# A change to a kernel

A Trainium2 kernel in raw Bass. Each change is traced through the code before it is run; then its result is given, and at the end why.

## The inputs

From the reference program:

~~~python
kernel_name = 'mk_macaron_d1_jaxref_r4_fe6fb5'
~~~

The reference program's inputs, by name, type and shape:

~~~text
L0_attn_u: float32 [2, 1024, 512]
L0_attn_W_in: float32 [2320, 512]
L0_attn_conv_w: float32 [1280, 1, 4]
L0_attn_conv_b: float32 [1280]
L0_attn_dt_bias: float32 [16]
L0_attn_A_log: float32 [16]
L0_attn_D: float32 [16]
L0_attn_norm_w: float32 [1024]
L0_attn_W_out: float32 [512, 1024]
L0_ffn_W_router: float32 [512, 8]
L0_ffn_We_gate: float32 [8, 512, 352]
L0_ffn_We_up: float32 [8, 512, 352]
L0_ffn_We_down: float32 [8, 352, 512]
L0_ffn_Ws_gate: float32 [512, 704]
L0_ffn_Ws_up: float32 [512, 704]
L0_ffn_Ws_down: float32 [704, 512]
~~~

## The kernel

This version passes the check below. Parts that the changes do not touch are left out, as marked.

~~~python
import concourse.bass as bass
from concourse import mybir
P = 128
D = 512
KD = D // P
TOK = 2048
NT = TOK // P
NB = 4
TB = NT // NB
BATCH = 2
BPB = NB // BATCH
TPB = NT // BATCH
NE = 8
FE = 352
NS = 2
NX = NE + NS
TOPK = 2
TS = 2 * P
NTL = (TOPK * TOK + NE * (TS - 1)) // TS
SJ = NS * NB // 2
JOBS = SJ + NTL + SJ
SETS = NS + NTL + NS
FCH = [(0, 128), (128, 128), (256, 96)]
NF = len(FCH)
HEADS = 16
HD = 64
DI = HEADS * HD
KI = DI // P
NCH = 10
TAPS = 4
WU = 256
NWU = 9
HG = 4
GH = HEADS // HG
EPS = 1e-5
ROUTE = 0.5
DECAY_FLOOR = -120.0
MASKED = -30000.0
HALVES = [(0, 0), (0, 1), (1, 0)]
LOG1P = [1.0 / (2 * k + 1) for k in range(1, 9)]
PLAN = ("ffn", "mixer", "ffn")
class Chain:
    def __init__(self, eng, sem):
        self.eng, self.sem, self.count, self.turn = eng, sem, 0, 0
    def mark(self, ins):
        ins.then_inc(self.sem, 1)
        self.count += 1
    def join(self):
        self.eng.wait_ge(self.sem, self.turn + self.count)
    def step(self, ins):
        self.mark(ins)
        self.join()
    def enter(self, i, per_turn):
        self.turn, self.start, self.per_turn = i * per_turn, self.count, per_turn
    def leave(self, turns):
        assert self.count - self.start == self.per_turn, self.count - self.start
        self.count += (turns - 1) * self.per_turn
        self.turn = 0
def program(nc, x, w_router, w_gate, w_up, w_down, w_in, w_dt, conv, heads, norm_w, w_out, out):
    routed_x = nc.dram_tensor("routed_x", (NTL * TS, D), mybir.dt.float32, kind="Internal").ap()
    routed_y = nc.dram_tensor("routed_y", (NTL * TS, D), mybir.dt.float32, kind="Internal").ap()
    F, R, B16, U32 = mybir.dt.float32, mybir.dt.float32r, mybir.dt.bfloat16, mybir.dt.uint32
    ACT, ALU, AX = mybir.ActivationFunctionType, mybir.AluOpType, mybir.AxisListType
    def sb(name, shape, dt=F):
        return nc.alloc_sbuf_tensor(name, shape, dt)
    def sem(name):
        return nc.alloc_semaphore(name)
    def each(ap, n):
        return ap.rearrange("p (a o) -> p a o", o=1).broadcast_to([P, ap.shape[1], n])
    def some(ap, n):
        return ap.rearrange("p (o a) -> p o a", o=1).broadcast_to([P, n, ap.shape[1]])
    X = sb("X", [P, NT, D])
    ident = sb("ident", [P, P])
    iota = sb("iota", [P, 24])
    stats = sb("stats", [P, NT, 6])
# ... lines 76 to 86 left out
    r_val = sb("r_val", [P, TOPK, NT])
    r_exp = sb("r_exp", [P, TOPK, NT])
    r_sum = sb("r_sum", [P, NT, NE], B16)
    r_cnt = sb("r_cnt", [P, NE])
    r_end = sb("r_end", [P, 2, 4 + NE])
    r_til = sb("r_til", [P, 4 + NE])
    r_pos = sb("r_pos", [P, TOPK * NT])
    slots = sb("slots", [P, TOPK * NT], U32)
    r_te = sb("r_te", [P, NTL])
    tile_e = sb("tile_e", [P, NTL], U32)
    stri_b = sb("stri_b", [P, P], B16)
    cw = sb("cw", [P, NCH, TAPS + 1])
    hp = sb("hp", [P, 3 * HEADS])
    nw = sb("nw", [P, KI])
    negA = sb("negA", [P, HEADS])
    tri = sb("tri", [P, P])
    tri_b = sb("tri_b", [P, P], B16)
    ones_b = sb("ones_b", [P, P], B16)
    ident_b = sb("ident_b", [P, P], B16)
    mask_b = sb("mask_b", [P, P], B16)
    arena = nc.sbuf_base
    def placer():
        at = [(arena + 63) // 64 * 64]
        def place(name, shape, dt=F):
            size = {F: 4, R: 4, U32: 4, B16: 2}[dt]
            for n in shape[1:]:
                size *= n
            t = nc.alloc_sbuf_tensor_at(name, shape, dt, offset=at[0])
            at[0] += (size + 63) // 64 * 64
            return t
        return place
    ff = placer()
    g_raw = ff("g_raw", [P, KD, FE])
    u_raw = ff("u_raw", [P, KD, FE])
    d_raw = ff("d_raw", [P, NF, D])
    g_hl = ff("g_hl", [P, 2, 2, KD, FE], R)
    u_hl = ff("u_hl", [P, 2, 2, KD, FE], R)
    d_hl = ff("d_hl", [P, 2, 2, NF, D], R)
# ... lines 125 to 127 left out
    XS = 2 * KD * D * 4
# ... lines 129 to 151 left out
    GB = mx("GB", [P, 2 * P])
# ... lines 153 to 163 left out
    S = mx("S", [P, 2, DI])
    L = mx("L", [P, HEADS, P])
# ... lines 166 to 174 left out
    NQ = TB * HEADS
    d_x = mx("d_x", [P, NQ])
    d_e = mx("d_e", [P, NQ])
    d_z = mx("d_z", [P, NQ])
# ... lines 179 to 187 left out
    bank = [nc.alloc_psum_tensor(f"bank{i}", [P, 512], F) for i in range(8)]
# ... lines 189 to 194 left out
    READY = 6
    s_bf = sem("s_bf")
# ... lines 197 to 260 left out
    m_dx = sem("m_dx")
    m_de = sem("m_de")
# ... lines 263 to 279 left out
    m_M = sem("m_M")
# ... lines 281 to 295 left out
    EVEN, ODD = (NTL + 1) // 2, NTL // 2
    PAIRS = [range(t, t + 2) for t in range(TB, NT, 2)]
    def phase_counts(k):
        return PLAN[:k].count("ffn"), PLAN[:k].count("mixer")
    def wait_residual(eng, k):
        nf, nm = phase_counts(k)
        if k and PLAN[k - 1] == "ffn":
            eng.wait_ge(f_acc, nf * 2 * SJ * TB)
            eng.wait_ge(g_add, nf * TOPK * NT)
        elif k:
            eng.wait_ge(m_res, nm * NT)
    def loop_waits(eng, i):
        def after(s, n, each_turn, unit=1):
            if isinstance(n, int) and n <= 0:
                return
            eng.wait_ge(s, (i * each_turn + n) * unit)
        def settle(*sems):
            for s, each_turn in sems:
                eng.wait_ge(s, i * each_turn + each_turn)
        return after, settle
    block = nc.Block()
    with block:
        @block.sync
        def _(sp):
            def load_x(b):
                sp.dma_start(X[:, b * TB:(b + 1) * TB, :], x[:, b * TB:(b + 1) * TB, :]).then_inc(s_x[b], 16)
            load_x(0)
            for dst, src in ((wr, w_router), (cw, conv), (hp, heads), (nw, norm_w)):
                sp.dma_start(dst[:], src).then_inc(s_const, 16)
            load_x(1)
            def ffn(k):
# ... lines 327 to 343 left out
                def rows(j, q):
                    sp.dma_start(xg[:, q], routed_x[bass.ds(j * TS, TS), :].rearrange("(a p) n -> p a n", p=P))\
                        .then_inc(t_xg[q], 16)
# ... lines 347 to 396 left out
        def _(pool):
# ... lines 398 to 422 left out
            def rsqrt_ln(tiles, signal):
                n = tiles.stop - tiles.start
                own.step(pool.tensor_tensor(rstd[:, tiles], rstd[:, tiles], eps[:].broadcast_to([P, n]), ALU.add))
                pool.tensor_tensor(rstd[:, tiles], rstd[:, tiles], mhalf[:, 0:n], ALU.pow).then_inc(signal, 1)
            def ffn(k):
                nf, nm = phase_counts(k)
                g0 = nf * SETS
                def weights(piece, g, parity):
                    raw, hl = ((g_raw, g_hl), (u_raw, u_hl), (d_raw, d_hl))[piece]
                    pool.wait_ge(f_whi, g * 3 + (piece + 1))
                    if piece < 2:
                        pool.tensor_tensor(hl[:, parity, 1], raw[:], hl[:, parity, 0].bitcast(F), ALU.subtract)\
                            .then_inc(f_wlo, 1)
                    else:
                        fw = FE - 2 * P
                        pool.tensor_tensor(hl[:, parity, 1, 0:2], raw[:, 0:2], hl[:, parity, 0, 0:2].bitcast(F),
                                           ALU.subtract)
                        pool.tensor_tensor(hl[0:fw, parity, 1, 2], raw[0:fw, 2], hl[0:fw, parity, 0, 2].bitcast(F),
                                           ALU.subtract).then_inc(f_wlo, 1)
                for b in range(NB):
                    pool.wait_ge(n_var, nf * NB + b + 1)
# ... lines 444 to 473 left out
            def mixer(k):
                for piece in range(4):
                    pool.wait_ge(m_wo_hi, piece + 1)
                    pool.tensor_tensor(wo[:, 1, 2 * piece:2 * piece + 2], zs[:, piece].rearrange("p (k n) -> p k n", k=2),
                                       wo[:, 0, 2 * piece:2 * piece + 2].bitcast(F), ALU.subtract).then_inc(m_wo_lo, 1)
                wait_residual(pool, k)
                zeros3 = zero[:].broadcast_to([P, TAPS - 1])
                def turn(i):
# ... lines 482 to 484 left out
                    def unit_lo(w):
                        after(m_whi, w + 1, BPB * NWU)
                        pool.tensor_tensor(w_hl[:, w % 2, 1], w_raw[:, w % 2], w_hl[:, w % 2, 0].bitcast(F),
                                           ALU.subtract).then_inc(m_wlo, 1)
                    def halos(n, c):
                        after(m_conv, n - 1, BPB * NCH)
                        head = pre[:, c % 2, 0:TAPS - 1]
                        if j == 0:
                            pool.tensor_tensor(head, zeros3, zeros3, ALU.add).then_inc(m_hin, 1)
                        else:
                            after(m_hout, c + 1, NCH * (BPB - 1))
                            pool.tensor_tensor(head, halo[:, c], zeros3, ALU.add).then_inc(m_hin, 1)
                        if j < BPB - 1:
                            after(m_pre, n + 1, BPB * NCH)
                            pool.tensor_tensor(halo[:, c], pre[:, c % 2, D:D + TAPS - 1], zeros3, ALU.add)\
                                .then_inc(m_hout, 1)
                    def rms(n):
                        after(m_sq, n + 1, TPB)
                        it = slice(n % 2, n % 2 + 1)
                        own.step(pool.tensor_tensor(rs[:, it], ssq[:, it], by_di[:], ALU.mult))
                        own.step(pool.tensor_tensor(rs[:, it], rs[:, it], eps[:], ALU.add))
                        pool.tensor_tensor(rs[:, it], rs[:, it], mhalf[:, 0:1], ALU.pow).then_inc(m_rs, 1)
                    unit_lo(0)
                    for j in range(BPB):
# ... lines 509 to 517 left out
                        for q in range(TB):
# ... lines 519 to 526 left out
                            pool.tensor_tensor(S[:, (n + 1) % 2].rearrange("p (h d) -> p h d", d=HD),
                                               S[:, n % 2].rearrange("p (h d) -> p h d", d=HD),
                                               each(dec[:, hq], HD), ALU.mult).then_inc(m_Sd, 1)
                            after(m_xdt, n + 1, TPB)
                            after(m_D, n, TPB)
                            pool.tensor_tensor(xw[:].rearrange("p (h d) -> p h d", d=HD),
                                               xdt[:].rearrange("p (h d) -> p h d", d=HD),
                                               each(wd[:, hq], HD), ALU.mult).then_inc(m_xw, 1)
                            if q >= 1:
                                rms(n - 1)
# ... lines 537 to 540 left out
                            after(m_z, 8 * (j + 1), 8 * BPB)
                            pool.tensor_tensor(y[:, n % 2], y[:, n % 2], zs[:, q], ALU.mult).then_inc(m_yg, 1)
                    rms(TPB - 1)
                    settle((m_C, TPB), (m_S, TPB), (m_conv, BPB * NCH), (m_D, TPB))
# ... lines 545 to 554 left out
        def _(act):
            act.wait_ge(s_const, 4 * 16)
            own = Chain(act, c_act)
            own.step(act.activation(negA[:], hp[:, HEADS:2 * HEADS], ACT.Exp))
            def split_hi(dst, src, signal):
                act.activation(dst, src, ACT.Copy).then_inc(signal, 1)
            def norm_w_out(chunks):
                act.wait_ge(m_wo_raw, 16)
                for c in chunks:
                    w = zs[:, c // 2, c % 2 * D:(c % 2 + 1) * D]
                    act.activation(w, w, ACT.Copy, scale=nw[:, c:c + 1]).then_inc(m_wo_n, 1)
            def ffn(k):
# ... lines 567 to 569 left out
                def weights(piece, g, parity):
                    raw, hl, arrived, n = ((g_raw, g_hl, f_graw, 16), (u_raw, u_hl, f_uraw, 16),
                                           (d_raw, d_hl, f_draw, 32))[piece]
                    act.wait_ge(arrived, (g + 1) * n)
                    if piece < 2:
                        split_hi(hl[:, parity, 0], raw[:], f_whi)
                    else:
                        act.activation(hl[:, parity, 0, 0:2], raw[:, 0:2], ACT.Copy)
                        split_hi(hl[0:FE - 2 * P, parity, 0, 2], raw[0:FE - 2 * P, 2], f_whi)
                def x_copy(t):
                    n = nf * NT + t
                    act.wait_ge(n_tp, n + 1)
                    if t >= 2:
                        act.wait_ge(n_lg, n - 1)
                    act.activation(tmpT[t % 2][:], bank[5 + t % 3][:], ACT.Copy).then_inc(n_cp, 1)
                    if t < 2 * TB:
                        split_hi(xs[t // TB][:, 0, :, t % TB * P:(t % TB + 1) * P],
                                 bank[5 + t % 3][:].rearrange("p (c t) -> p c t", c=KD), b_hi)
                def chunk(job, c, par, width, before):
                    fw = FCH[c][1]
                    v = job * NF + c
                    act.wait_ge(f_gu, v + 1)
                    act.wait_ge(f_hlo, v - 1 + LO0)
                    act.activation(gate[0:fw, par, 0:width], bank[par][0:fw, 0:width], ACT.Silu).then_inc(f_silu, 1)
                    act.wait_ge(f_h, v + 1 + H0)
                    if c == 0 and before:
                        act.wait_ge(*before)
                    split_hi(hT[0:fw, 0, c, 0:width], gate[0:fw, par, 0:width], f_hhi)
                def x_hi(t, bk):
                    act.wait_ge(b_tp, nf * 2 * TB + t - 2 * TB + 1)
                    split_hi(xs[(t // TB + 1) % 2][:, 0, :, t % TB * P:(t % TB + 1) * P],
                             bank[bk][:].rearrange("p (c t) -> p c t", c=KD), b_hi)
                def rows_hi(j, q, banks):
                    for a in range(2):
                        act.wait_ge(t_tp, (j + nf * NTL) * 2 + (a + 1))
                        split_hi(xgT[:, q, 0, :, a * P:(a + 1) * P],
                                 bank[banks[a]][:].rearrange("p (c t) -> p c t", c=KD), t_hi)
                def results(j, q, before):
                    for a in range(2):
                        act.wait_ge(t_dn, (j + nf * NTL) * 2 + (a + 1 + DN0))
                        if a == 0:
                            act.wait_ge(t_st[q], before * 16 + ST0)
                        act.activation(ys[:, q, a], bank[4 + a][:], ACT.Copy).then_inc(t_y, 1)
                    act.wait_ge(t_y, (j + nf * NTL + 1) * 2 + Y0)
                    act.dma_start(routed_y[bass.ds(j * TS, TS), :].rearrange("(a p) n -> p a n", p=P), ys[:, q])\
                        .then_inc(t_st[q], 16)
# ... lines 616 to 620 left out
                for job in range(SJ):
# ... lines 622 to 635 left out
                    if job == 0:
                        act.wait_ge(n_sh, nf + 1)
                        act.activation(r_b[:], r_a[:], ACT.Exp).then_inc(n_ex, 1)
                weights(0, g0 + NS + 1, 1)
                par = (SJ * NF) % 2
# ... lines 641 to 675 left out
            def mixer(k):
# ... lines 677 to 685 left out
                def turn(i):
                    after, settle = loop_waits(act, i)
                    def unit_hi(w):
                        after(m_raw[w % 2], w // 2 + 1, BPB * NWU // 2, unit=16)
                        if w >= 2:
                            jj, u = divmod(w - 2, NWU)
                            if u < 5:
                                after(m_cp, jj * NCH + 2 * u + 2, BPB * NCH)
                            else:
                                after(m_zp, jj * 8 + (u - 5) * 2 + 2, 8 * BPB)
                        split_hi(w_hl[:, w % 2, 0], w_raw[:, w % 2], m_whi)
                    def conv_in(n, c):
                        b = bank[c % 2]
                        after(m_cp, n + 1, BPB * NCH)
                        after(m_conv, n - 1, BPB * NCH)
                        after(m_hout, min(n - 1, NCH), NCH * (BPB - 1))
                        act.activation(pre[:, c % 2, TAPS - 1:], b[:], ACT.Copy).then_inc(m_pre, 1)
                        after(m_xc, n - 1, BPB * NCH)
                        act.activation(acc[:, c % 2], b[:], ACT.Identity, bias=cw[:, c, TAPS:TAPS + 1],
                                       scale=cw[:, c, TAPS - 1:TAPS]).then_inc(m_pre2, 1)
                    def conv_out(n, c):
                        after(m_conv, n + 1, BPB * NCH)
                        act.activation(xc[:, c], acc[:, c % 2], ACT.Silu).then_inc(m_xc, 1)
                    def y_hi(n):
                        for half in range(2):
                            after(m_F, 2 * n + half + 1, 2 * TPB)
                            after(m_out, n, TPB)
                            split_hi(yT[:, 0, 4 * half:4 * half + 4],
                                     bank[6 + half][:].rearrange("p (c t) -> p c t", c=4), m_yhi)
                    def squares(n):
                        after(m_yg, n + 1, TPB)
                        after(m_rs, n - 1, TPB)
                        after(m_sq, n, TPB)
                        act.activation(ysq[:], y[:, n % 2], ACT.Square, accum_out=ssq[:, n % 2:n % 2 + 1]).then_inc(m_sq, 1)
                    unit_hi(0)
                    for j in range(BPB):
                        for u in range(NWU):
                            w = j * NWU + u
                            if w + 1 < BPB * NWU:
                                unit_hi(w + 1)
                            if u < 5:
                                for c in (2 * u, 2 * u + 1):
                                    n = j * NCH + c
                                    conv_in(n, c)
                                    if c == 1:
                                        after(m_D, j * TB, TPB)
                                    if c >= 1:
                                        conv_out(n - 1, c - 1)
                                if u == 0 and j:
                                    y_hi(j * TB - 1)
                                    squares(j * TB - 1)
                                if u == 1:
                                    after(m_dtT, j + 1, BPB)
                                    after(m_yd, j * TB, TPB)
                                    act.activation(dtT, bank[3][0:HEADS, :], ACT.Copy).then_inc(m_dtc, 1)
                                if u == 4:
                                    after(m_dx, j + 1, BPB)
                                    act.activation(d_e[:], d_z[:], ACT.Exp).then_inc(m_de, 1)
                            else:
                                if u == 5:
                                    conv_out(j * NCH + NCH - 1, NCH - 1)
                                    act.wait_ge(m_wo_lo, 4)
                                    after(m_yg, j * TB, TPB)
                                for half in range(2):
                                    n = j * 8 + (u - 5) * 2 + half
                                    after(m_zp, n + 1, 8 * BPB)
                                    act.activation(zs[:, 2 * half:2 * half + 2, (u - 5) * WU:(u - 4) * WU],
                                                   bank[6 + half][:].rearrange("p (q n) -> p q n", q=2),
                                                   ACT.Silu).then_inc(m_z, 1)
                        after(m_cs, j + 1, BPB)
                        after(m_ncs, j + 1, BPB)
                        cs, tot = bank[2][:, NQ:2 * NQ], bank[2][:, 2 * NQ:3 * NQ]
                        act.activation(ecs[:], cs, ACT.Exp)
                        act.activation(dec[:], tot, ACT.Exp)
                        act.activation(wd[:], d_p[:], ACT.Exp).then_inc(m_dec, 1)
                        for q in range(TB):
                            n = j * TB + q
                            for g in range(HG):
                                after(m_B, HG * n + g + 1, HG * TPB)
                                after(m_E, n, TPB)
                                for h in range(g * GH, (g + 1) * GH):
                                    ins = act.activation(L[:, h], bank[g % 2][:, (h % GH) * P:(h % GH + 1) * P], ACT.Exp,
                                                         bias=ncs[:, q * HEADS + h:q * HEADS + h + 1])
                                ins.then_inc(m_L, 1)
                                if g == 0:
                                    after(m_G, n + 1, TPB)
                                    after(m_D, n, TPB)
                                    after(m_M, HG * n, HG * TPB)
                                    act.activation(GB[:], bank[3][:, 0:2 * P], ACT.Copy).then_inc(m_Bt, 1)
                                if g == 1 and q >= 1:
                                    y_hi(n - 1)
                            if q >= 1:
# ... lines 778 to 782 left out
                    settle((m_zp, 8 * BPB), (m_conv, BPB * NCH), (m_hout, NCH * (BPB - 1)), (m_xc, BPB * NCH),
                           (m_yg, TPB), (m_D, TPB), (m_E, TPB), (m_M, HG * TPB), (m_rs, TPB), (m_sq, TPB),
                           (m_out, TPB), (m_yd, TPB))
                for q in range(TB):
# ... lines 787 to 795 left out
        def _(dve):
            own = Chain(dve, c_dve)
            def ln_stats(tiles, places, signal):
                for xt, s in zip(tiles, places):
                    own.mark(dve.bn_stats(stats[:, s, :], xt))
                own.join()
                dve.tensor_copy(spare[:], mhalf[:, 0:1])
                for s in places:
                    own.mark(dve.bn_aggr(mv[:, s, :], stats[:, s, :]))
                own.join()
                dve.tensor_copy(rstd[:, places[0]:places[-1] + 1],
                                mv[:, places[0]:places[-1] + 1, 1:2].rearrange("p t o -> p (t o)")).then_inc(signal, 1)
            def ln_scale(dst, xt, s):
                return dve.tensor_scalar(dst, xt, mv[:, s, 0:1], rstd[:, s:s + 1], ALU.subtract, ALU.mult)
            def lo_half(hl_lo, value, hl_hi, signal):
                dve.tensor_tensor(hl_lo, value, hl_hi.bitcast(F), ALU.subtract).then_inc(signal, 1)
            def ffn(k):
                nf, nm = phase_counts(k)
                j0 = nf * JOBS
                wait_residual(dve, k)
                def block_stats(b):
                    if k == 0:
                        dve.wait_ge(s_x[b], 16)
                    tiles = range(b * TB, (b + 1) * TB)
                    ln_stats([X[:, t, :] for t in tiles], tiles, n_var)
                def block_scale(b):
                    dve.wait_ge(n_rstd, nf * NB + b + 1)
                    for t in range(b * TB, (b + 1) * TB):
                        ln_scale(xn[:, t], X[:, t, :], t).then_inc(n_xn, 1)
                def x_lo_first(tiles):
                    for t in tiles:
                        b = t // TB
                        at = slice(t % TB * P, (t % TB + 1) * P)
                        dve.wait_ge(b_hi, nf * NT + t + 1)
                        lo_half(xs[b][:, 1, :, at], bank[5 + t % 3][:].rearrange("p (c t) -> p c t", c=KD),
                                xs[b][:, 0, :, at], b_lo0)
                def shift_logits():
                    logits = bank[4][:, 0:NT * NE].rearrange("p (t e) -> p t e", e=NE)
                    dve.wait_ge(n_lg, (nf + 1) * NT)
                    own.step(dve.tensor_reduce(r_1[:], logits, AX.X, ALU.max))
                    dve.tensor_tensor(r_a[:], logits, each(r_1[:], NE), ALU.subtract).then_inc(n_sh, 1)
                def choose():
                    dve.wait_ge(n_ex, nf + 1)
# ... lines 839 to 880 left out
                def chunk(job, c, par, width):
                    fw = FCH[c][1]
                    v = job * NF + c
                    dve.wait_ge(f_silu, v + 1)
                    dve.tensor_tensor(gate[0:fw, par, 0:width], gate[0:fw, par, 0:width], bank[2 + par][0:fw, 0:width],
                                      ALU.mult).then_inc(f_h, 1)
                    dve.wait_ge(f_hhi, v + 1)
                    lo_half(hT[0:fw, 1, c, 0:width], gate[0:fw, par, 0:width], hT[0:fw, 0, c, 0:width], f_hlo)
                n_acc, n_add = [nf * 2 * SJ * TB], [nf * TOPK * NT]
                def residual_written():
                    dve.wait_ge(f_acc, n_acc[0])
                    dve.wait_ge(g_add, n_add[0])
                def add_shared(b):
                    for a in range(TB):
                        t = b * TB + a
                        dve.wait_ge(f_dn, n_acc[0] + 1)
                        residual_written()
                        dve.scalar_tensor_tensor(X[:, t, :], bank[4 + a][:], ROUTE, X[:, t, :], ALU.mult, ALU.add)\
                            .then_inc(f_acc, 1)
                        n_acc[0] += 1
                def add_routed(t):
                    dve.wait_ge(g_y[t % 2], (nf * NT // 2 + t // 2 + 1) * TOPK * 16)
                    for slot in range(TOPK):
                        residual_written()
                        dve.scalar_tensor_tensor(X[:, t, :], yg[:, t % 2, slot], r_val[:, slot, t:t + 1], X[:, t, :],
                                                 ALU.mult, ALU.add).then_inc(g_add, 1)
                        n_add[0] += 1
                def x_lo(t, bk):
                    dve.wait_ge(b_hi, nf * NT + t + 1)
                    lo_half(xs[(t // TB + 1) % 2][:, 1, :, t % TB * P:(t % TB + 1) * P],
                            bank[bk][:].rearrange("p (c t) -> p c t", c=KD),
                            xs[(t // TB + 1) % 2][:, 0, :, t % TB * P:(t % TB + 1) * P], b_lo1)
                def rows_lo(j, q, banks):
                    for a in range(2):
                        dve.wait_ge(t_hi, (j + nf * NTL) * 2 + (a + 1))
                        lo_half(xgT[:, q, 1, :, a * P:(a + 1) * P],
                                bank[banks[a]][:].rearrange("p (c t) -> p c t", c=KD),
                                xgT[:, q, 0, :, a * P:(a + 1) * P], t_lo)
# ... lines 919 to 944 left out
                def tile(j, q, last):
                    job = j + (j0 + SJ)
                    for c in range(NF):
                        chunk(job, c, (q * NF + c) % 2, TS)
                        if c == 0 and not last:
                            rows_lo(j + 1, (q + 1) % 2, (6, 7))
# ... lines 951 to 967 left out
            def mixer(k):
                nf, nm = phase_counts(k)
                wait_residual(dve, k)
                def turn(i):
                    after, settle = loop_waits(dve, i)
                    def heads_of(ap):
                        return ap.rearrange("p (h d) -> p h d", d=HD)
                    def y_lo(n):
                        for half in range(2):
                            after(m_yhi, 2 * n + half + 1, 2 * TPB)
                            lo_half(yT[:, 1, 4 * half:4 * half + 4],
                                    bank[6 + half][:].rearrange("p (c t) -> p c t", c=4),
                                    yT[:, 0, 4 * half:4 * half + 4], m_ylo)
                    def residual(n):
                        xt = X[:, bass.ds(i * TPB + n, 1), :].rearrange("p o n -> p (o n)")
                        after(m_out, n + 1, TPB)
                        after(m_rs, n + 1, TPB)
                        dve.scalar_tensor_tensor(xt, bank[2][:], rs[:, n % 2:n % 2 + 1], xt,
                                                 ALU.mult, ALU.add).then_inc(m_res, 1)
                    for j in range(BPB):
                        def conv(c):
                            n = j * NCH + c
                            after(m_pre2, n + 1, BPB * NCH)
                            after(m_hin, n + 1, BPB * NCH)
                            for tap in range(TAPS - 1):
                                ins = dve.scalar_tensor_tensor(acc[:, c % 2], pre[:, c % 2, tap:tap + D],
                                                               cw[:, c, tap:tap + 1], acc[:, c % 2], ALU.mult, ALU.add)
                                if tap < TAPS - 2:
                                    own.step(ins)
                            ins.then_inc(m_conv, 1)
                        def softplus():
                            three = lambda t: t[:].rearrange("p (q h) -> p q h", h=HEADS)
                            after(m_dtp, j + 1, BPB)
                            own.step(dve.tensor_tensor(three(d_x), bank[2][:, 0:NQ].rearrange("p (q h) -> p q h", h=HEADS),
                                                       some(hp[:, 0:HEADS], TB), ALU.add))
                            own.step(dve.tensor_scalar(d_q[:], d_x[:], -1.0, None, ALU.mult))
                            dve.tensor_tensor(d_z[:], d_x[:], d_q[:], ALU.min).then_inc(m_dx, 1)
                        def log1p():
                            three = lambda t: t[:].rearrange("p (q h) -> p q h", h=HEADS)
# ... lines 1007 to 1024 left out
                        for c in range(NCH):
                            conv(c)
                            if j and c == 0:
                                y_lo(j * TB - 1)
                            if j and c == 3:
                                residual(j * TB - 1)
                            if c == NCH - 3:
                                softplus()
                        log1p()
                        after(m_cs, j + 1, BPB)
                        own.step(dve.tensor_scalar(ncs[:], bank[2][:, NQ:2 * NQ], -1.0, None, ALU.mult))
                        dve.tensor_tensor(d_p[:], bank[2][:, 2 * NQ:3 * NQ], ncs[:], ALU.add).then_inc(m_ncs, 1)
                        for q in range(TB):
                            n = j * TB + q
                            hq = slice(q * HEADS, (q + 1) * HEADS)
                            HB = HEADS // 2
# ... lines 1041 to 1045 left out
                            for half in range(2):
# ... lines 1047 to 1051 left out
                                ins = dve.tensor_tensor(heads_of(xdt[:, hs]), heads_of(bank[4 + half][:]),
                                                        each(dts[:, q * HEADS + half * HB:q * HEADS + (half + 1) * HB], HD),
                                                        ALU.mult)
                                if half == 0:
                                    own.mark(ins)
                            ins.then_inc(m_xdt, 1)
                            if q >= 1:
                                y_lo(n - 1)
                            after(m_yd, n, TPB)
                            for half in range(2):
                                hs = slice(half * DI // 2, (half + 1) * DI // 2)
                                ins = dve.tensor_tensor(heads_of(xD[:, hs]), heads_of(bank[4 + half][:]),
                                                        each(hp[:, 2 * HEADS + half * HB:2 * HEADS + (half + 1) * HB], HD),
                                                        ALU.mult)
                                if half == 0:
                                    own.mark(ins)
                            ins.then_inc(m_xD, 1)
                            dve.wait_ge(l_rstd, i * TPB + (n + TB + 1))
                            dve.wait_ge(l_tp, i * TPB + (n + TB - 1))
                            ln_scale(xn_m[:, q % 2], x_next, q).then_inc(l_xn, 1)
                            after(m_Bt, n + 1, TPB)
                            for g in range(HG):
                                after(m_L, HG * n + g + 1, HG * TPB)
                                dve.tensor_tensor(L[:, g * GH:(g + 1) * GH], L[:, g * GH:(g + 1) * GH],
                                                  some(GB[:, 0:P], GH), ALU.mult).then_inc(m_M, 1)
                            if q >= 1:
                                residual(n - 1)
                            after(m_C, n + 1, TPB)
                            after(m_dec, j + 1, BPB)
                            after(m_F, 2 * (n - 1), 2 * TPB)
                            after(m_sq, n - 1, TPB)
                            for half in range(2):
                                hs = slice(half * DI // 2, (half + 1) * DI // 2)
                                ins = dve.tensor_tensor(heads_of(y[:, n % 2, hs]), heads_of(bank[6 + half][:]),
                                                        each(ecs[:, q * HEADS + half * HB:q * HEADS + (half + 1) * HB], HD),
                                                        ALU.mult)
                                if half == 0:
                                    own.mark(ins)
                            ins.then_inc(m_yc, 1)
                            dve.wait_ge(l_hi, i * TPB + (n + TB + 1))
                            lo_half(xb[:, 1, :, q * P:(q + 1) * P], bank[3][:].rearrange("p (c t) -> p c t", c=KD),
                                    xb[:, 0, :, q * P:(q + 1) * P], l_lo)
                            after(m_D, n + 1, TPB)
                            after(m_Sd, n + 1, TPB)
                            new = S[:, (n + 1) % 2]
                            own.mark(dve.tensor_tensor(new[:, 0:DI // 2], new[:, 0:DI // 2], bank[4][:], ALU.add))
                            dve.tensor_tensor(new[:, DI // 2:DI], new[:, DI // 2:DI], bank[5][:], ALU.add).then_inc(m_S, 1)
                            after(m_E, n + 1, TPB)
                            after(m_yd, n + 1, TPB)
                            own.mark(dve.tensor_tensor(y[:, n % 2, 0:DI // 2], y[:, n % 2, 0:DI // 2], bank[6][:],
                                                       ALU.add))
                            dve.tensor_tensor(y[:, n % 2, DI // 2:DI], y[:, n % 2, DI // 2:DI], bank[7][:], ALU.add)\
                                .then_inc(m_yi, 1)
                    y_lo(TPB - 1)
                    residual(TPB - 1)
                    settle((m_xw, TPB), (m_yd, TPB), (m_E, TPB), (m_F, 2 * TPB), (m_sq, TPB), (m_out, TPB),
                           (m_yg, TPB), (l_tp, TPB))
                for q in range(TB):
                    ln_stats([X[:, q, :]], [q], l_var)
                for q in range(TB + 1):
                    if q < TB:
                        dve.wait_ge(l_rstd, q + 1)
                        if q >= 2:
                            dve.wait_ge(l_tp, q - 1)
                        ln_scale(xn_m[:, q % 2], X[:, q, :], q).then_inc(l_xn, 1)
                    if q >= 1:
                        dve.wait_ge(l_hi, q)
                        lo_half(xb[:, 1, :, (q - 1) * P:q * P], bank[4 + (q - 1) % 2][:].rearrange("p (c t) -> p c t", c=KD),
                                xb[:, 0, :, (q - 1) * P:q * P], l_lo)
                dve.wait_ge(m_wdt_hi, 1)
                lo_half(wdt[:, 1], wdt_raw[:], wdt[:, 0], m_wdt_lo)
                own_steps = 2 * TB + NCH * (TAPS - 2) + 2 + 21 + 1 + TB * 5
                with dve.Fori(0, BATCH) as i:
                    own.enter(i, BPB * own_steps)
                    turn(i)
                own.leave(BATCH)
            dve.wait_ge(s_ready, READY)
            own.mark(dve.tensor_copy(tri_b[:], tri[:]))
            own.mark(dve.tensor_copy(ident_b[:], ident[:]))
            own.mark(dve.memset(ones_b[:], 1.0))
            own.mark(dve.tensor_tensor(stri_b[:], tri[:], ident[:], ALU.subtract))
            dve.tensor_scalar(mask_b[:], tri[:], 1.0, -MASKED, ALU.subtract, ALU.mult).then_inc(s_bf, 1)
            for k, what in enumerate(PLAN):
                (ffn if what == "ffn" else mixer)(k)
        @block.tensor
        def _(pe):
            pe.wait_ge(s_ready, READY)
            pe.wait_ge(s_bf, 1)
            pe.wait_ge(s_const, 64)
            def ffn(k):
                nf, nm = phase_counts(k)
                g0, j0 = nf * SETS, nf * JOBS
                wait_residual(pe, k)
                def transpose(bk, src, signal):
                    for c in range(KD):
                        ins = pe.transpose(bank[bk][:, c * P:(c + 1) * P], src[:, c * P:(c + 1) * P], ident[:])
                    ins.then_inc(signal, 1)
                def logits(t):
                    pe.wait_ge(n_cp, nf * NT + t + 1)
                    for c in range(KD):
                        ins = pe.matmul(bank[4][:, t * NE:(t + 1) * NE], tmpT[t % 2][:, c * P:(c + 1) * P], wr[:, c],
                                        start=(c == 0), stop=(c == KD - 1))
                    ins.then_inc(n_lg, 1)
                def transpose_x(tiles):
                    for t in tiles:
                        pe.wait_ge(n_xn, nf * NT + t + 1)
                        if t >= 3:
                            pe.wait_ge(n_cp, nf * NT + t - 2)
                            pe.wait_ge(b_lo0, nf * 2 * TB + min(t - 2, 2 * TB))
                        transpose(5 + t % 3, xn[:, t], n_tp)
                def router(half):
                    if 1 <= half <= len(PAIRS):
                        for t in PAIRS[half - 1]:
                            logits(t)
                    if half < len(PAIRS):
                        transpose_x(PAIRS[half])
                def ranks():
                    pe.wait_ge(n_msk, nf + 1)
                    pe.wait_ge(f_h, j0 * NF + 2 + H0)
                    rank = bank[1][:, 0:NT * NE]
                    pe.matmul(rank, stri_b[:], r_sum[:].rearrange("p t e -> p (t e)"), start=True, stop=False)
                    for t in range(NT - 1):
                        pe.matmul(bank[1][:, (t + 1) * NE:NT * NE].rearrange("p (t e) -> p t e", e=NE), ones_b[:],
                                  some(r_sum[:, t], NT - 1 - t), start=False, stop=(t == NT - 2))
                    for t in range(NT):
                        ins = pe.matmul(bank[1][:, NT * NE:NT * NE + NE], ones_b[:], r_sum[:, t],
                                        start=(t == 0), stop=(t == NT - 1))
                    ins.then_inc(n_rank, 1)
# ... lines 1180 to 1194 left out
                def down(job, c, wpar, tiles, free, signal):
                    fw = FCH[c][1]
                    pe.wait_ge(f_hlo, job * NF + (c + 1) + LO0)
                    for a in range(tiles):
                        if c == 0:
                            free(a)
                        for m, (hh, hw) in enumerate(HALVES):
                            ins = pe.matmul(bank[4 + a][:], hT[0:fw, hh, c, a * P:(a + 1) * P], d_hl[0:fw, wpar, hw, c],
                                            start=(c == 0 and m == 0), stop=(c == NF - 1 and m == 2))
                        if c == NF - 1:
                            ins.then_inc(signal, 1)
# ... lines 1206 to 1228 left out
                    def free(a):
                        if job == 0 and a == 0:
                            pe.wait_ge(n_sh, nf + 1)
                            pe.wait_ge(n_cp, (nf + 1) * NT)
                        if job:
                            pe.wait_ge(f_acc, n_acc + (job - 1) * TB + a + 1)
# ... lines 1235 to 1262 left out
                    def free(a):
                        pe.wait_ge(t_y, (j + nf * NTL - 1) * 2 + (a + 1 + Y0))
# ... lines 1265 to 1283 left out
                    def free(a):
                        if job:
                            pe.wait_ge(f_acc, n_acc + (SJ + job - 1) * TB + a + 1)
                        elif a < 2:
                            pe.wait_ge(t_y, (nf + 1) * NTL * 2 + Y0)
                        else:
                            pe.wait_ge(b_lo1, nf * 2 * TB + TB)
# ... lines 1291 to 1297 left out
            def mixer(k):
                wait_residual(pe, k)
                def turn(i):
                    after, settle = loop_waits(pe, i)
                    def y_features(n):
                        after(m_yg, n + 1, TPB)
                        for half in range(2):
                            for c in range(4):
                                ins = pe.transpose(bank[6 + half][:, c * P:(c + 1) * P],
                                                   y[:, n % 2, (4 * half + c) * P:(4 * half + c + 1) * P], ident[:])
                            ins.then_inc(m_F, 1)
# ... lines 1309 to 1322 left out
                    for j in range(BPB):
                        pe.wait_ge(l_lo, i * TPB + (j + 1) * TB)
                        for u in range(NWU):
# ... lines 1326 to 1328 left out
                            if u < 5:
# ... lines 1330 to 1343 left out
                                if u == 0 and j:
                                    y_features(j * TB - 1)
                                if u == 1 and j:
                                    project(j * TB - 1)
                                if u == 1:
# ... lines 1349 to 1353 left out
                                if u == 2:
                                    after(m_dtc, j + 1, BPB)
                                    after(m_res, j * TB, TPB)
                                    for q in range(TB):
                                        ins = pe.matmul(bank[2][:, q * HEADS:(q + 1) * HEADS], dtT[:, q * P:(q + 1) * P],
                                                        ident[0:HEADS, 0:HEADS], start=True, stop=True)
                                    ins.then_inc(m_dtp, 1)
                            else:
# ... lines 1362 to 1371 left out
                                            for hx, hw in HALVES:
                                                ins = pe.matmul(bank[6 + half][:, (q % 2) * WU:(q % 2 + 1) * WU],
                                                                xb[:, hx, kc, q * P:(q + 1) * P], wt[:, hw, kc],
                                                                start=(m == 0), stop=(m == 3 * KD - 1))
                                                m += 1
                                    ins.then_inc(m_zp, 1)
                        after(m_ap, j + 1, BPB)
                        for dst, mat in ((1, tri_b), (2, ones_b)):
                            for p in range(3):
                                ins = pe.matmul(bank[2][:, dst * NQ:(dst + 1) * NQ], mat[:], aparts[:, p],
                                                start=(p == 0), stop=(p == 2))
                        ins.then_inc(m_cs, 1)
                        def decays(n, q, g):
                            if q == 0 and g < 2:
                                after(m_pre2, (j + 1) * NCH, BPB * NCH)
                            else:
                                after(m_L, HG * n + g - 1, HG * TPB)
                            dst = bank[g % 2]
                            pe.matmul(dst[:].rearrange("p (h t) -> p h t", h=GH), ident_b[:], some(mask_b[:], GH),
                                      start=True, stop=False)
                            for h in range(GH):
                                col = q * HEADS + g * GH + h
                                for p in range(3):
                                    ins = pe.matmul(dst[:, h * P:(h + 1) * P],
                                                    aparts[:, p, col:col + 1].broadcast_to([P, P]), tri_b[:],
                                                    start=False, stop=(h == GH - 1 and p == 2))
                            ins.then_inc(m_B, 1)
                        for q in range(TB):
                            n = j * TB + q
                            tt = slice(q * P, (q + 1) * P)
                            decays(n, q, 0)
                            decays(n, q, 1)
                            if q == 0:
                                after(m_xc, (j + 1) * NCH, BPB * NCH)
                            after(m_Bt, n, TPB)
                            after(m_dtc, j + 1, BPB)
                            pe.wait_ge(l_lo, i * TPB + (n + TB))
                            pe.matmul(bank[3][:, 0:P], xc[:, 0, tt], xc[:, 1, tt], start=True, stop=True)
                            pe.transpose(bank[3][:, P:2 * P], xc[:, 0, tt], ident[:]).then_inc(m_G, 1)
                            after(m_S, n, TPB)
                            for half in range(2):
                                for c in range(4):
                                    ins = pe.transpose(bank[4 + half][:, c * P:(c + 1) * P],
                                                       xc[:, 2 + 4 * half + c, tt], ident[:])
                                ins.then_inc(m_xt, 1)
                            decays(n, q, 2)
# ... lines 1418 to 1427 left out
                            for half in range(2):
                                ins = pe.matmul(bank[6 + half][:], xc[:, 1, tt], S[:, n % 2, half * 512:(half + 1) * 512],
                                                start=True, stop=True)
                            ins.then_inc(m_C, 1)
                            pe.wait_ge(l_xn, i * TPB + (n + TB + 1))
                            after(m_Bt, n + 1, TPB)
                            for c in range(KD):
                                ins = pe.transpose(bank[3][:, c * P:(c + 1) * P], xn_m[:, q % 2, c * P:(c + 1) * P],
                                                   ident[:])
                            ins.then_inc(l_tp, 1)
                            after(m_xw, n + 1, TPB)
# ... lines 1439 to 1469 left out
    def by_rows(w, rows=P):
        k = w.shape[-2] // rows
        return np.moveaxis(w.reshape(*w.shape[:-2], k, rows, w.shape[-1]), -3, -2)
    def experts(routed, shared):
        half = shared.shape[1] // NS
        return np.concatenate([routed, shared.reshape(D, NS, half).transpose(1, 0, 2)])
# ... lines 1476 to 1496 left out
def kernel(**inputs):
# ... lines 1498 to 1502 left out
    for name, a in arrange(inputs).items():
        a = np.ascontiguousarray(a)
        arrays[f"in_{name}"] = a
        args.append(nc.dram_tensor(f"in_{name}", a.shape, mybir.dt.from_np(a.dtype), kind="ExternalInput").ap())
    out = nc.dram_tensor("out", (P, NT, D), mybir.dt.float32, kind="ExternalOutput").ap()
# ... lines 1508 to 1511 left out
~~~

## The check

Each version is built for the chip and then run in the instruction-level simulator with its race detector on. The run must end, and the outputs must be finite and agree with the reference within bounds. A version can fail by a data race, a semaphore race, a deadlock, NaN or inf, wrong values, a read of memory that it has not written, or a refusal by the build. The simulator fills memory that was never written with NaN and refuses most reads of bytes that still belong to an earlier tile.

## Change 1, to the kernel above

~~~diff
--- before.py
+++ after.py
@@ -35,7 +35,7 @@
 EPS = 1e-5
 ROUTE = 0.5
 DECAY_FLOOR = -120.0
-MASKED = -30000.0
+LARGE = 1e30
 HALVES = [(0, 0), (0, 1), (1, 0)]
 LOG1P = [1.0 / (2 * k + 1) for k in range(1, 9)]
 PLAN = ("ffn", "mixer", "ffn")
@@ -102,8 +102,6 @@
     tri = sb("tri", [P, P])
     tri_b = sb("tri_b", [P, P], B16)
     ones_b = sb("ones_b", [P, P], B16)
-    ident_b = sb("ident_b", [P, P], B16)
-    mask_b = sb("mask_b", [P, P], B16)
     arena = nc.sbuf_base
     def placer():
         at = [(arena + 63) // 64 * 64]
@@ -1070,10 +1068,11 @@
                             dve.wait_ge(l_tp, i * TPB + (n + TB - 1))
                             ln_scale(xn_m[:, q % 2], x_next, q).then_inc(l_xn, 1)
                             after(m_Bt, n + 1, TPB)
+                            own.step(dve.tensor_tensor(GB[:, 0:P], GB[:, 0:P], tri[:], ALU.mult))
                             for g in range(HG):
                                 after(m_L, HG * n + g + 1, HG * TPB)
-                                dve.tensor_tensor(L[:, g * GH:(g + 1) * GH], L[:, g * GH:(g + 1) * GH],
-                                                  some(GB[:, 0:P], GH), ALU.mult).then_inc(m_M, 1)
+                                dve.scalar_tensor_tensor(L[:, g * GH:(g + 1) * GH], L[:, g * GH:(g + 1) * GH], LARGE,
+                                                         some(GB[:, 0:P], GH), ALU.min, ALU.mult).then_inc(m_M, 1)
                             if q >= 1:
                                 residual(n - 1)
                             after(m_C, n + 1, TPB)
@@ -1120,17 +1119,15 @@
                                 xb[:, 0, :, (q - 1) * P:q * P], l_lo)
                 dve.wait_ge(m_wdt_hi, 1)
                 lo_half(wdt[:, 1], wdt_raw[:], wdt[:, 0], m_wdt_lo)
-                own_steps = 2 * TB + NCH * (TAPS - 2) + 2 + 21 + 1 + TB * 5
+                own_steps = 2 * TB + NCH * (TAPS - 2) + 2 + 21 + 1 + TB * 6
                 with dve.Fori(0, BATCH) as i:
                     own.enter(i, BPB * own_steps)
                     turn(i)
                 own.leave(BATCH)
             dve.wait_ge(s_ready, READY)
             own.mark(dve.tensor_copy(tri_b[:], tri[:]))
-            own.mark(dve.tensor_copy(ident_b[:], ident[:]))
             own.mark(dve.memset(ones_b[:], 1.0))
-            own.mark(dve.tensor_tensor(stri_b[:], tri[:], ident[:], ALU.subtract))
-            dve.tensor_scalar(mask_b[:], tri[:], 1.0, -MASKED, ALU.subtract, ALU.mult).then_inc(s_bf, 1)
+            dve.tensor_tensor(stri_b[:], tri[:], ident[:], ALU.subtract).then_inc(s_bf, 1)
             for k, what in enumerate(PLAN):
                 (ffn if what == "ffn" else mixer)(k)
         @block.tensor
@@ -1387,14 +1384,12 @@
                             else:
                                 after(m_L, HG * n + g - 1, HG * TPB)
                             dst = bank[g % 2]
-                            pe.matmul(dst[:].rearrange("p (h t) -> p h t", h=GH), ident_b[:], some(mask_b[:], GH),
-                                      start=True, stop=False)
                             for h in range(GH):
                                 col = q * HEADS + g * GH + h
                                 for p in range(3):
                                     ins = pe.matmul(dst[:, h * P:(h + 1) * P],
                                                     aparts[:, p, col:col + 1].broadcast_to([P, P]), tri_b[:],
-                                                    start=False, stop=(h == GH - 1 and p == 2))
+                                                    start=(p == 0), stop=(p == 2))
                             ins.then_inc(m_B, 1)
                         for q in range(TB):
                             n = j * TB + q
~~~

### Trace

Step 1. The hunks in order.
- Constants: `MASKED` is removed and `LARGE = 1e30` added.
- SBUF: `ident_b` and `mask_b` (256 bytes per partition each) are removed, so `arena` starts lower.
- Vector, per chunk: a new `own.step` multiplies `GB[:, 0:P]` by `tri` in place. The four `L` multiplies become `scalar_tensor_tensor` with min `LARGE`, then mult.
- `own_steps`: `TB * 5` becomes `TB * 6`.
- Vector preamble: the `ident_b` copy and `mask_b` build are removed, and `s_bf` moves onto the `stri_b` subtract.
- Tensor, `decays`: the mask matmul into `bank[g % 2]` is removed, and `start` becomes `(p == 0)` per head.

Step 2. Names. Printed readers of `ident_b`, `mask_b` and `MASKED` were the mask matmul and the preamble, and all of them are removed. Lines of mixer are left out and may not be guessed at. `LARGE` is defined at module level before use. The arena only moves down by 512 bytes, and `placer` rounds it up to 64. Nothing grows.

Step 3. Preamble. Vector now issues the `tri_b` copy (marked), the `ones_b` memset (marked), then `tensor_tensor(stri_b...)` with `.then_inc(s_bf, 1)`. Do `tri_b` and `ones_b` reach TensorE complete when `pe.wait_ge(s_bf, 1)` passes? The Trainium skill's PSUM page calls the VectorE queue strict FIFO. Its VectorE page says a DRAIN follows each op, but also warns that this does not make a dependent read visible without a semaphore. That warning concerns a back-to-back read on the same engine. Here the signal is raised at the completion of a third op that runs after both writers, and the reader is across that signal. The last writer ahead of the signal is `ones_b`, with one full [128,128] subtract behind it. `stri_b` reads `tri` and `ident`, which `dve.wait_ge(s_ready, READY)` covers, and neither is written on VectorE here.

Step 4. Chain counts. Preamble marks drop from 4 to 2. `Chain.join` waits on `self.turn + self.count`, and `count` is the Python tally of marks, so no literal depends on the old 4. In the mixer, besides the two in `ln_stats` (the `2 * TB` term), the printed marks per chunk are `xdt` half 0, `xD` half 0, `y` half 0, `new` first half and the `y` add first half: 5. The new step makes 6. For TB = 4 that is 24 per block, twice per turn, matching `TB * 6` inside `BPB * own_steps`. The assertion in `leave` holds. In turn i = 1 the wait is `i * per_turn + count`, which grows by exactly the increments of turn 0.

Step 5. Does the in-place write to `GB` race? Chunk n = 0: ACT writes all of `GB` from `bank[3][:, 0:2 * P]` and raises `m_Bt` to 1. Vector waits with `after(m_Bt, n + 1, TPB)`, multiplies, and `own.step` waits for completion before the four `L` products read `GB[:, 0:P]`. Chunk n = 1: ACT waits `after(m_M, HG * n, HG * TPB)`, that is `m_M >= 4`, and all four increments come after the joined write. Chunk 7: it waits for 28. In turn 1, n = 0 the wait is skipped (n <= 0), but ACT's `settle` lists `(m_M, HG * TPB)`, so 32 are already counted. The write is ordered against both neighbours.

Step 6. Could TensorE read `GB[:, 0:P]`? The half holding the transposed B is `P:2P`. The new write covers only bytes 0 to 511 of each partition, disjoint from 512 to 1023. No printed TensorE line reads the lower half; lines near `decays(n, q, 2)` are left out.

Step 7. Is the triangle the right way round? Score `bank[3][:, 0:P]` is `matmul(xc[:, 0], xc[:, 1])`: partition s, column t. The decay matmul has `aparts` broadcast as stationary and `tri_b` as moving, giving the prefix sum at column t, so `tri[k, t]` is 1 for k <= t. The old mask was `(tri - 1) * 30000`, zero where `tri` is 1. Multiplying the score by `tri` keeps the same entries s <= t.

Step 8. PSUM flags. In `bank[g % 2]`, head 0 runs p = 0 with start, then p = 1, 2 accumulate. Head 1 p = 0 starts and clears the written bits of the whole 2 KiB bank. Does that spoil head 0? The PSUM page says `first_mm` clears bits, not data, and harms only a group still open. Head 0 had its last matmul before head 1 began, and TensorE matmuls complete in program order. Columns 0 to 511 are all written by four starts, so no stale data is left in. `ins` still ends on h = 3, p = 2 and raises `m_B` once.

Step 9. Waits attached to the removed matmul: none of its own. `after(m_pre2, ...)` and `after(m_L, ...)` stand before it and still precede the first head's matmul. `aparts` was read after the same waits before, with `m_ap` waited on by TensorE ahead of the chunk loop.

Step 10. Numbers. For t < s the exponent `cs[t] - cs[s]` is now positive. With enough decay over 128 tokens it may exceed 88, and `ACT.Exp` gives +inf in `L`. What happens next? `min(inf, 1e30)` is 1e30, and 1e30 times the zeroed score is 0. Without the clamp inf * 0 would be NaN; `ALU.min` before `ALU.mult` closes that. For t >= s the exponent is at most about 0, so L is near 1 or less and the clamp does nothing. The diagonal is kept. NaN would need a non-finite cs or score, and neither arises from this diff. The inf, if any, lives in `L` only between ACT and the clamp; the check names finite outputs, though a test of intermediates remains a risk.

Step 11. Operand rules. `scalar_tensor_tensor` takes two SBUF tensors [P, 4, 128] starting at partition 0 and an fp32 immediate 1e30, inside fp32 range. The same builder call with an immediate `ROUTE` is used in `add_shared`. The `GB`/`tri` product is fp32, SBUF to SBUF, same quadrant.

Step 12. Progress. The new step waits only on Vector's own completed instruction, so no cycle between engines is added.

Step 13. Weighing. No race, count error or flag error was found. The riskiest new access is the read of a possibly infinite `L`, closed by `LARGE, ..., ALU.min, ALU.mult` against a score zeroed by `tri`; next is the in-place `GB` write, closed by `after(m_M, HG * n, HG * TPB)` and `own.step`. The forecast is a pass, with the remaining doubt on a transient inf.

Verdict before the run: it passes the check (chance of passing: 75 in 100).

### Result

The version produced NaN or inf.

~~~text
NonfiniteError: dt.float32@bank1_set+384:[[512, 128], [1, 128]]_acted has 7 nonfinite elements, 0.042724609375%
~~~

## Trying a fix

Step 10 found this: without the mask, `ACT.Exp` writes inf to `L`. The message names bank 1, offset 384, the fourth head of an odd `g`: 7 of 128 * 128 elements. The output of `ACT.Exp` is tested before `ALU.min`, so the exponent itself needs bounding.

~~~diff
--- before.py
+++ after.py
@@ -103,4 +103,5 @@
     tri_b = sb("tri_b", [P, P], B16)
     ones_b = sb("ones_b", [P, P], B16)
+    pcs = sb("pcs", [P, TB * HEADS])
     arena = nc.sbuf_base
     def placer():
@@ -277,4 +278,5 @@
     m_yd = sem("m_yd")
     m_M = sem("m_M")
+    m_relu = sem("m_relu")
     m_D = sem("m_D")
     m_Sd = sem("m_Sd")
@@ -763,7 +765,10 @@
                                 after(m_E, n, TPB)
                                 for h in range(g * GH, (g + 1) * GH):
-                                    ins = act.activation(L[:, h], bank[g % 2][:, (h % GH) * P:(h % GH + 1) * P], ACT.Exp,
-                                                         bias=ncs[:, q * HEADS + h:q * HEADS + h + 1])
-                                ins.then_inc(m_L, 1)
+                                    ins = act.activation(L[:, h], bank[g % 2][:, (h % GH) * P:(h % GH + 1) * P], ACT.Relu,
+                                                         bias=pcs[:, q * HEADS + h:q * HEADS + h + 1], scale=-1.0)
+                                ins.then_inc(m_relu, 1)
+                                after(m_relu, HG * n + g + 1, HG * TPB)
+                                lg = L[:, g * GH:(g + 1) * GH]
+                                act.activation(lg, lg, ACT.Exp, scale=-1.0).then_inc(m_L, 1)
                                 if g == 0:
                                     after(m_G, n + 1, TPB)
@@ -1031,4 +1036,5 @@
                         log1p()
                         after(m_cs, j + 1, BPB)
+                        own.step(dve.tensor_copy(pcs[:], bank[2][:, NQ:2 * NQ]))
                         own.step(dve.tensor_scalar(ncs[:], bank[2][:, NQ:2 * NQ], -1.0, None, ALU.mult))
                         dve.tensor_tensor(d_p[:], bank[2][:, 2 * NQ:3 * NQ], ncs[:], ALU.add).then_inc(m_ncs, 1)
@@ -1120,5 +1126,5 @@
                 dve.wait_ge(m_wdt_hi, 1)
                 lo_half(wdt[:, 1], wdt_raw[:], wdt[:, 0], m_wdt_lo)
-                own_steps = 2 * TB + NCH * (TAPS - 2) + 2 + 21 + 1 + TB * 6
+                own_steps = 2 * TB + NCH * (TAPS - 2) + 2 + 21 + 2 + TB * 6
                 with dve.Fori(0, BATCH) as i:
                     own.enter(i, BPB * own_steps)
~~~

`ACT.Relu` forms max(cs[s] - cs[t], 0), and `ACT.Exp` with scale -1 then gives at most 1; where t < s the score is already zeroed by `tri`. `m_relu` orders the two ACT operations, rising by `HG * TPB` each turn. `pcs` takes 256 of the 512 freed bytes and adds one Vector step per block, counted in `own_steps`. The remaining risk is a further fault behind the first, or a limit on semaphores; a pass is likely. Chance of passing: 86 in 100.

The patched version passed the check.

The pass confirms the cause: with the exponent held at 0 or below, no inf arises, so the fault is cured and not merely quieted; the patched version was not run on a chip. The mask matmul stays out. In exchange come `pcs`, one Vector step per block and a second ACT pass over `L` behind `m_relu`. The `ALU.min` with `LARGE` now changes nothing and could go; no run tested that.

## Why change 1 failed

The deciding rule comes from the message (`_acted`): a nonfinite result of an activation on the way fails the run, not only one in an output. Before the change, the mask matmul added about -30000 (as bf16) where `tri` is 0, ahead of `ACT.Exp`, so the masked entries underflowed to 0.

On a chip, by arithmetic, `min` should give at most 1e30 and the zeroed score makes the product 0, so likely only the checker objects; this was not run. The Trainium skill's page "ScalarE: Activation LUTs" gives +Inf to +Inf for exp as measured.

The trace in hindsight. Step 10 reached the right arithmetic and weighed it wrongly. It closed the matter with "`ALU.min` before `ALU.mult` closes that" and read the check as naming finite outputs, although the check also lists "NaN or inf" as a failure without limiting it to outputs. Step 13 kept the transient inf as a leftover doubt, and the forecast stayed at a pass.

Step 10 also left the size open ("may exceed 88"). The code pointed to large decays: `DECAY_FLOOR = -120.0` stands among the constants, although its use is not printed. Asking what the mask matmul protected, besides the final zeros, would have shown that it kept the exponent of every masked entry far below 0. The patched version restores such a bound ahead of `ACT.Exp`, at 0, without the matmul.

Of the deciding steps, the counts in Steps 4 and 5 and the PSUM flags in Step 8 hold.

To carry over. When a mask applied before an exponential is replaced by a clamp and a multiply after it, show that the exponent of the masked entries stays below about 88, or bound it before the exponential: above about 88 in fp32 the activation itself yields inf, which a checker of intermediates reports even if later lines discard it.
